# A change to a kernel

A Trainium2 kernel in Tile. Each change is traced through the code before it is run; then its result is given, and at the end why.

## The inputs

From the reference program:

~~~python
kernel_name = 'mk_seq_postln_d1_jaxref_r4_7253f3'
~~~

The reference program's inputs, by name, type and shape:

~~~text
L0_attn_x: float32 [8, 1024, 256]
L0_attn_Wq: float32 [256, 256]
L0_attn_bq: float32 [256]
L0_attn_Wk: float32 [256, 256]
L0_attn_bk: float32 [256]
L0_attn_Wv: float32 [256, 256]
L0_attn_bv: float32 [256]
L0_attn_Wo: float32 [256, 256]
L0_attn_bo: float32 [256]
L0_attn_ln_g: float32 [256]
L0_attn_ln_b: float32 [256]
L0_ffn_ln1_g: float32 [256]
L0_ffn_ln1_b: float32 [256]
L0_ffn_w1: float32 [1024, 256]
L0_ffn_b1: float32 [1024]
L0_ffn_ln2_g: float32 [1024]
L0_ffn_ln2_b: float32 [1024]
L0_ffn_w2: float32 [256, 1024]
L0_ffn_b2: float32 [256]
~~~

## The kernel

This version passes the check below.

~~~python
from contextlib import ExitStack
import concourse.bass as bass
import concourse.tile as tile
from concourse import mybir
from concourse.masks import make_identity
from concourse._compat import with_exitstack
F32 = mybir.dt.float32
I32 = mybir.dt.int32
F32R = mybir.dt.float32r
AF = mybir.ActivationFunctionType
ALU = mybir.AluOpType
AX = mybir.AxisListType
P = 128
EPS = 1e-5
XBUFS = 9
LAG = 6
RING = 10
ROUND = 12582912.0
@with_exitstack
def attn_ffn_postln_kernel(
    ctx: ExitStack,
    tc: tile.TileContext,
    x: bass.AP,
    wqkv: bass.AP,
    wo: bass.AP,
    w1: bass.AP,
    w2: bass.AP,
    rows: bass.AP,
    cols: bass.AP,
    out: bass.AP,
):
    nc = tc.nc
    B, N, C = x.shape
    HID = w1.shape[1]
    D = 16
    H = C // D
    KC = C // P
    HC = HID // P
    NT = N // P
    G = 4
    NB = NT // G
    TB = G * P
    const = ctx.enter_context(tc.tile_pool(name="const", bufs=1))
    xpool = ctx.enter_context(tc.tile_pool(name="xpool", bufs=XBUFS))
    small = ctx.enter_context(tc.tile_pool(name="small", bufs=4))
    big = ctx.enter_context(tc.tile_pool(name="big", bufs=1))
    ps = ctx.enter_context(tc.tile_pool(name="ps", bufs=2, space=bass.MemoryType.PSUM))
    wqkv_sb = const.tile([P, KC, 3 * C], F32, name="wqkv_sb")
    wo_sb = const.tile([P, KC, C], F32, name="wo_sb")
    t1 = const.tile([P, KC, HID], F32R, name="t1")
    t2 = const.tile([P, HC, C + 2], F32R, name="t2")
    rows_sb = const.tile([P, 3, C], F32, name="rows_sb")
    cols_sb = const.tile([P, cols.shape[1]], F32, name="cols_sb")
    blocks = [(b, g) for b in range(B) for g in range(NB)]
    xs = {}
    def of_block(dram, i):
        b, g = blocks[i]
        return dram[b].rearrange("(p t) c -> p t c", p=P)[:, g * G : (g + 1) * G, :]
    def load(i):
        if i < len(blocks):
            xs[i] = xpool.tile([P, G, C], F32, tag="x", name=f"x_{i}")
            nc.sync.dma_start(xs[i], of_block(x, i))
    w3 = wqkv.rearrange("(k p) o -> p k o", p=P)
    bkv = const.tile([P, 2 * KC], F32, name="bkv")
    b1 = const.tile([P, HC], F32, name="b1")
    load(0)
    nc.scalar.dma_start(wqkv_sb[:, :, C : 2 * C], w3[:, :, C : 2 * C])
    with nc.allow_non_contiguous_dma("vectors of 512 and 1024"):
        nc.gpsimd.dma_start(bkv, rows[C : 3 * C].rearrange("(i p) -> p i", p=P))
    nc.scalar.dma_start(wqkv_sb[:, :, 0:C], w3[:, :, 0:C])
    nc.gpsimd.dma_start(rows_sb[:, 0, :], rows[0:C].partition_broadcast(P))
    load(1)
    nc.scalar.dma_start(cols_sb, cols)
    nc.scalar.dma_start(wo_sb, wo.rearrange("(k p) o -> p k o", p=P))
    nc.scalar.dma_start(wqkv_sb[:, :, 2 * C :], w3[:, :, 2 * C :])
    nc.gpsimd.dma_start(
        rows_sb[:, 1:3, :].rearrange("p a c -> p (a c)"),
        rows[3 * C : 5 * C].partition_broadcast(P),
    )
    with nc.allow_non_contiguous_dma("vectors of 512 and 1024"):
        nc.gpsimd.dma_start(b1, rows[5 * C :].rearrange("(i p) -> p i", p=P))
    for i in range(2, XBUFS):
        load(i)
    bq_b, bo_b, b2_b = rows_sb[:, 0, :], rows_sb[:, 1, :], rows_sb[:, 2, :]
    ln_g, ln_b = cols_sb[:, 0:2], cols_sb[:, 2:4]
    ln1_g, ln1_b = cols_sb[:, 4:6], cols_sb[:, 6:8]
    ln2_g, ln2_b = cols_sb[:, 8:16], cols_sb[:, 16:24]
    ident = const.tile([P, P], F32, name="ident")
    make_identity(nc, ident)
    ones = const.tile([P, P], F32, name="ones")
    nc.vector.memset(ones, 1.0)
    mhalf = const.tile([P, 2 * G], F32, name="mhalf")
    nc.vector.memset(mhalf, -0.5)
    pick = const.tile([2, 2, P], F32, name="pick")
    for i in range(2):
        nc.vector.tensor_scalar(pick[:, i, :], ones[:2, :], ident[:2, i : i + 1], None, ALU.mult)
    mask = const.tile([P, P], F32, name="mask")
    nc.gpsimd.memset(mask, 1.0)
    mask3 = mask.rearrange("p (h d) -> p h d", d=D)
    nc.gpsimd.affine_select(
        out=mask3, in_=mask3, compare_op=ALU.is_ge, fill=0.0, base=0,
        pattern=[[-D, P // D], [0, D]], channel_multiplier=1,
    )
    nc.gpsimd.affine_select(
        out=mask3, in_=mask3, compare_op=ALU.is_ge, fill=0.0, base=D - 1,
        pattern=[[D, P // D], [0, D]], channel_multiplier=-1,
    )
    def finish_all(steps):
        while True:
            try:
                next(steps)
            except StopIteration as end:
                return end.value
    def power(v, name):
        n = v.shape[1]
        y = small.tile([P, 2 * G], F32, tag="ny", name=f"ny_{name}")[:, :n]
        t = small.tile([P, 2 * G], F32, tag="nt", name=f"nt_{name}")[:, :n]
        nc.gpsimd.tensor_tensor(y, v, mhalf[:, :n], ALU.pow)
        yield LAG
        nc.vector.tensor_tensor(t, y, y, ALU.mult)
        yield
        nc.vector.scalar_tensor_tensor(t, t, -0.5, v, ALU.mult, ALU.mult)
        yield
        nc.vector.scalar_tensor_tensor(y, t, 1.5, y, ALU.add, ALU.mult)
        return y
    gs1 = const.tile([P, KC], F32, name="gs1")
    inv2 = const.tile([P, 1], F32, name="inv2")
    bh = const.tile([P, HC], F32, name="bh")
    shift = const.tile([P, 1], F32, name="shift")
    gm = const.tile([P, HC], F32, name="gm")
    g2sum = const.tile([P, C], F32, name="g2sum")
    bout = const.tile([P, C], F32, name="bout")
    def quantise(w, t_sb, inv, name):
        n = w.shape[0] // P * w.shape[1]
        o = min(w.shape[1], 512)
        def pieces(what):
            for k in range(w.shape[0] // P):
                for c in range(0, w.shape[1], o):
                    piece = big.tile([P, TB], F32, tag="u", bufs=RING, name=f"{what}_{name}_{k}_{c}")
                    nc.sync.dma_start(piece[:, :o], w[k * P : (k + 1) * P, c : c + o])
                    yield k, c, piece[:, :o]
        def ahead(it):
            last = next(it)
            for piece in it:
                yield last
                last = piece
            yield last
        part = small.tile([P, 8], F32, tag="part", name=f"part_{name}")
        for i, (k, c, piece) in enumerate(ahead(pieces("wm"))):
            yield
            nc.vector.tensor_reduce(
                part[:, i : i + 1], piece, AX.X, ALU.add, apply_absolute_value=True
            )
        yield
        one = small.tile([P, 1], F32, tag="one", name=f"one_{name}")
        nc.vector.tensor_reduce(one, part[:, : n // o], AX.X, ALU.add)
        yield
        total = ps.tile([P, TB], F32, tag="tp", bufs=1, name=f"total_{name}")
        nc.tensor.matmul(total[:, 0:1], ones, one, start=True, stop=True)
        mean = small.tile([P, 1], F32, tag="mean", name=f"mean_{name}")
        nc.vector.tensor_scalar(mean, total[:, 0:1], 1.0 / (P * n), 1e-5, ALU.mult, ALU.max)
        scale = small.tile([P, 1], F32, tag="scale", name=f"scale_{name}")
        nc.vector.reciprocal(scale, mean)
        nc.vector.reciprocal(inv, scale)
        for k, c, piece in ahead(pieces("wq")):
            yield
            nc.vector.tensor_scalar(piece, piece, scale, 1.0, ALU.mult, ALU.min)
            nc.vector.tensor_scalar(piece, piece, -1.0, ROUND, ALU.max, ALU.add)
            nc.vector.tensor_scalar(t_sb[:, k, c : c + o], piece, ROUND, None, ALU.subtract)
    def rows_of(w, vecs, n, name):
        m = vecs(0).shape[1]
        pr = ps.tile([P, TB], F32, tag="tp", bufs=1, name=f"pr_{name}")
        for j in range(n):
            nc.tensor.matmul(pr[:m, :C], vecs(j), w(j), start=(j == 0), stop=(j == n - 1))
        row = big.tile([P, TB], F32, tag="u", bufs=RING, name=f"row_{name}")[:m, :C]
        nc.vector.tensor_copy(row, pr[:m, :C])
        yield
        pb = ps.tile([P, 2, C], F32, tag="tp", bufs=1, name=f"pb_{name}")
        for i in range(m):
            nc.tensor.matmul(
                pb[:, i, :], pick[:m, i, :], row, start=(i == 0), stop=(i == m - 1),
                skip_group_check=True,
            )
        return pb
    def prepare1():
        inv1 = const.tile([P, 1], F32, name="inv1")
        yield from quantise(w1, t1, inv1, "w1")
        nc.vector.tensor_scalar(gs1, ln1_g, inv1, None, ALU.mult)
        yield
        pb = ps.tile([P, TB], F32, tag="tp", bufs=1, name="pb1")
        for j in range(HC):
            for k in range(KC):
                nc.tensor.matmul(
                    pb[:, j : j + 1], t1[:, k, j * P : (j + 1) * P].bitcast(F32),
                    ln1_b[:, k : k + 1], start=(j == 0 and k == 0),
                    stop=(j == HC - 1 and k == KC - 1), skip_group_check=True,
                )
        nc.vector.scalar_tensor_tensor(bh, pb[:, 0:HC], inv1, b1, ALU.mult, ALU.add)
    def prepare2():
        yield from quantise(w2, t2, inv2, "w2")
        yield
        gb = cols_sb[:, 8:24].rearrange("p (v j) -> p v j", v=2)
        pg = yield from rows_of(
            lambda j: t2[:, j, :C].bitcast(F32), lambda j: gb[:, :, j], HC, "2"
        )
        nc.vector.tensor_copy(g2sum, pg[:, 0, :])
        nc.vector.scalar_tensor_tensor(bout, pg[:, 1, :], inv2, b2_b, ALU.mult, ALU.add)
        yield
        power = const.tile([P, HC], F32, name="power")
        nc.vector.tensor_scalar(
            power.bitcast(I32), ln2_g.bitcast(I32), -0x800000, None, ALU.bitwise_and
        )
        nc.vector.tensor_scalar(
            gm.bitcast(I32), ln2_g.bitcast(I32), 0x7FFFFF, 0x3F800000,
            ALU.bitwise_and, ALU.bitwise_or,
        )
        inv = const.tile([P, HC], F32, name="inv_gm")
        nc.vector.reciprocal(inv, gm)
        nc.vector.tensor_copy(t2[:, :, C], inv)
        nc.vector.tensor_tensor(t2[:, :, C + 1], inv, t2[:, :, C].bitcast(F32), ALU.subtract)
        for j in range(HC):
            if j % 2 == 0:
                yield
            nc.vector.tensor_scalar(
                t2[:, j, :C], t2[:, j, :C].bitcast(F32), power[:, j : j + 1], None, ALU.mult
            )
    rs2_all = const.tile([P, B * NT], F32, name="rs2_all")
    wo_c = const.tile([P, KC, C], F32, name="wo_c")
    crow = const.tile([P, C], F32, name="crow")
    def prepare0():
        yield
        pc = yield from rows_of(
            lambda k: wo_sb[:, k, :], lambda k: ln_b[:, k : k + 1], KC, "0"
        )
        nc.vector.tensor_tensor(crow, pc[:, 0, :], bo_b, ALU.add)
        yield
        pm = ps.tile([P, TB], F32, tag="tp", bufs=1, name="ps_mean")
        for k in range(KC):
            nc.vector.tensor_scalar(
                wo_c[:, k, :], wo_sb[:, k, :], ln_g[:, k : k + 1], None, ALU.mult
            )
            nc.tensor.matmul(
                pm[:, 0:C], ones, wo_c[:, k, :], start=(k == 0), stop=(k == KC - 1)
            )
        for k in range(KC):
            nc.vector.scalar_tensor_tensor(
                wo_c[:, k, :], pm[:, 0:C], -1.0 / C, wo_c[:, k, :], ALU.mult, ALU.add
            )
    order = ctx.enter_context(tc.manual_schedule())
    xT, q, qT, ekT, ek, pa = {}, {}, {}, {}, {}, {}
    es, mb, z, mx, a0, aT, sT, sm = {}, {}, {}, {}, {}, {}, {}, {}
    ys, mvo = {}, {}
    def x_of(i):
        return xs[i]
    def turned(dst, src, k, name):
        pt = ps.tile([P, TB], F32, tag="tp", bufs=1, name=name)
        for t in range(G):
            nc.tensor.transpose(pt[:, t * P : (t + 1) * P], src[:, t, k * P : (k + 1) * P], ident)
        nc.scalar.copy(dst, pt)
    def turn_x(i, k):
        if i >= len(blocks):
            return
        if k == 0:
            xT[i] = big.tile([P, KC, TB], F32, tag="xT", bufs=2, name=f"xT_{i}")
        turned(xT[i][:, k, :], x_of(i), k, f"ptx_{i}_{k}")
    def keys(i, c):
        b, g = blocks[i]
        if g == 0 and c == 0:
            mb[b] = small.tile([P, NB, KC], F32, tag="mb", name=f"mb_{b}")
            z[b] = small.tile([P, NB, KC], F32, tag="z", name=f"z_{b}")
        if c == 0:
            mx[i] = small.tile([P, KC], F32, tag="mx", name=f"mx_{i}")
            ekT[i] = []
        pk = ps.tile([P, TB], F32, tag="w", bufs=3, name=f"pk_{i}_{c}")
        for k in range(KC):
            nc.tensor.matmul(
                pk, wqkv_sb[:, k, C + c * P : C + (c + 1) * P], xT[i][:, k, :],
                start=(k == 0), stop=(k == KC - 1),
            )
        nc.vector.tensor_reduce(mx[i][:, c : c + 1], pk, AX.X, ALU.max)
        ekT[i].append(pk)
    def keys_bias(i):
        b, g = blocks[i]
        nb = small.tile([P, KC], F32, tag="nb", name=f"nb_{i}")
        nc.vector.tensor_tensor(mb[b][:, g, :], mx[i], bkv[:, 0:KC], ALU.add)
        more(1)
        nc.vector.tensor_tensor(nb, bkv[:, 0:KC], mb[b][:, g, :], ALU.subtract)
        mx[i] = nb
    def keys_exp(i):
        b, g = blocks[i]
        dst = big.tile([P, KC, TB], F32, tag="ekT", name=f"ekT_{i}")
        for c in range(KC):
            nc.scalar.activation(
                dst[:, c, :], ekT[i][c], AF.Exp, bias=mx[i][:, c : c + 1],
                accum_out=z[b][:, g, c : c + 1],
            )
        ekT[i] = dst
    def turn_keys(i, t):
        if t == 0:
            ek[i] = big.tile([P, G, C], F32, tag="ek", name=f"ek_{i}")
        pt = ps.tile([P, TB], F32, tag="tp", bufs=1, name=f"pte_{i}_{t}")
        for n in range(2):
            for c in range(KC):
                nc.tensor.transpose(
                    pt[:, (n * KC + c) * P : (n * KC + c + 1) * P],
                    ekT[i][:, c, (t + n) * P : (t + n + 1) * P], ident,
                )
        nc.scalar.copy(ek[i][:, t : t + 2, :].rearrange("p t c -> p (t c)"), pt)
    def queries(i, t):
        if t == 0:
            q[i] = big.tile([P, G, C], F32, tag="q", bufs=2, name=f"q_{i}")
        pq = ps.tile([P, 2, C], F32, tag="w", bufs=3, name=f"pq_{i}_{t}")
        for n in range(2):
            for k in range(KC):
                nc.tensor.matmul(
                    pq[:, n, :], xT[i][:, k, (t + n) * P : (t + n + 1) * P],
                    wqkv_sb[:, k, 0:C], start=(k == 0), stop=(k == KC - 1),
                )
        nc.vector.tensor_tensor(
            q[i][:, t : t + 2, :], pq, bq_b.unsqueeze(1).to_broadcast([P, 2, C]), ALU.add
        )
    def heads(i):
        return q[i].rearrange("p t (h d) -> p (t h) d", d=D)
    def queries_max(i):
        qm = small.tile([P, G * H], F32, tag="qm", bufs=2, name=f"qm_{i}")
        nc.vector.tensor_reduce(qm, heads(i), AX.X, ALU.max)
        nc.gpsimd.tensor_tensor(
            heads(i), heads(i), qm.unsqueeze(2).to_broadcast([P, G * H, D]), ALU.subtract
        )
    def queries_exp(i):
        nc.scalar.activation(heads(i), heads(i), AF.Exp)
    def queries_sum(i):
        rq = small.tile([P, G * H], F32, tag="rq", bufs=2, name=f"rq_{i}")
        nc.vector.tensor_reduce(rq, heads(i), AX.X, ALU.add)
        more(1)
        nc.vector.reciprocal(rq, rq)
        nc.gpsimd.tensor_tensor(
            heads(i), heads(i), rq.unsqueeze(2).to_broadcast([P, G * H, D]), ALU.mult
        )
    def turn_queries(i, k):
        if not 0 <= i < len(blocks):
            return
        if k == 0:
            qT[i] = big.tile([P, KC, TB], F32, tag="qT", bufs=2, name=f"qT_{i}")
        turned(qT[i][:, k, :], q[i], k, f"ptq_{i}_{k}")
    def keys_x(i, c):
        if c == 0:
            pa[i] = ps.tile([P, KC, C], F32, tag="w", bufs=3, name=f"pa_{i}")
        for t in range(G):
            nc.tensor.matmul(
                pa[i][:, c, :], ek[i][:, t, c * P : (c + 1) * P], x_of(i)[:, t, :],
                start=(t == 0), stop=(t == G - 1),
            )
    def blocks_sum(b):
        m = small.tile([P, KC], F32, tag="m", name=f"m_{b}")
        nc.vector.tensor_tensor(m, mb[b][:, 0, :], mb[b][:, 1, :], ALU.max)
        e = small.tile([P, NB, KC], F32, tag="e", name=f"e_{b}")
        more(1)
        nc.vector.tensor_tensor(
            e, mb[b], m.unsqueeze(1).to_broadcast([P, NB, KC]), ALU.subtract
        )
        nc.scalar.activation(e, e, AF.Exp)
        es[b] = e, m
    def blocks_weights(b):
        e, m = es[b]
        nc.vector.tensor_tensor(z[b], z[b], e, ALU.mult)
        more(1)
        nc.vector.tensor_tensor(m, z[b][:, 0, :], z[b][:, 1, :], ALU.add)
        more(1)
        nc.vector.reciprocal(m, m)
        more(1)
        nc.vector.tensor_tensor(e, e, m.unsqueeze(1).to_broadcast([P, NB, KC]), ALU.mult)
    def first_block(b):
        e, _ = es[b]
        for c in range(KC):
            nc.scalar.activation(
                a0[b][:, c, :], a0[b][:, c, :], AF.Copy, scale=e[:, 0, c : c + 1]
            )
    def second_block(b):
        e, _ = es[b]
        for c in range(KC):
            nc.vector.scalar_tensor_tensor(
                a0[b][:, c, :], pa[2 * b + 1][:, c, :], e[:, 1, c : c + 1], a0[b][:, c, :],
                ALU.mult, ALU.add,
            )
    def state_turn(b):
        pt = ps.tile([P, TB], F32, tag="tp", bufs=1, name=f"pta_{b}")
        for k in range(KC):
            for c in range(KC):
                nc.tensor.transpose(
                    pt[:, (k * KC + c) * P : (k * KC + c + 1) * P],
                    a0[b][:, c, k * P : (k + 1) * P], ident,
                )
        aT[b] = big.tile([P, KC, C], F32, tag="aT", name=f"aT_{b}")
        nc.scalar.copy(aT[b].rearrange("p k c -> p (k c)"), pt)
    def state_values(b):
        pst = ps.tile([P, TB], F32, tag="tp", bufs=1, name=f"pst_{b}")
        sT[b] = big.tile([P, KC, P], F32, tag="sT", name=f"sT_{b}")
        for c in range(KC):
            for k in range(KC):
                nc.tensor.matmul(
                    pst[:, c * P : (c + 1) * P],
                    wqkv_sb[:, k, 2 * C + c * P : 2 * C + (c + 1) * P],
                    aT[b][:, k, c * P : (c + 1) * P], start=(k == 0), stop=(k == KC - 1),
                )
        for c in range(KC):
            nc.vector.scalar_tensor_tensor(
                sT[b][:, c, :], pst[:, c * P : (c + 1) * P], bkv[:, KC + c : KC + c + 1],
                mask, ALU.add, ALU.mult,
            )
    def state_out(b, c):
        if c == 0:
            sm[b] = big.tile([P, KC, P + C], F32, tag="sm", name=f"sm_{b}")
        pm = ps.tile([P, TB], F32, tag="tp", bufs=1, name=f"psm_{b}_{c}")
        s0, m0 = (0, P) if c == 0 else (C, 0)
        nc.tensor.transpose(pm[:, s0 : s0 + P], sT[b][:, c, :], ident)
        nc.tensor.matmul(
            pm[:, m0 : m0 + C], sT[b][:, c, :], wo_c[:, c, :], start=True, stop=True
        )
        nc.scalar.copy(sm[b][:, c, :], pm[:, 0 : P + C])
    def attend(i, t):
        if not 0 <= i < len(blocks):
            return
        b, g = blocks[i]
        if t == 0:
            mvo[i] = small.tile([P, G, 2], F32, tag="mvo", name=f"mvo_{i}")
            ys[i] = big.tile([P, G, C], F32, tag="y", bufs=3, name=f"y_{i}")
        po = ps.tile([P, TB], F32, tag="w", bufs=3, name=f"po_{i}_{t}")
        for c in range(KC):
            nc.tensor.matmul(
                po[:, c * P : c * P + P + C], qT[i][:, c, t * P : (t + 1) * P],
                sm[b][:, c, :], start=(c == 0), stop=(c == KC - 1), skip_group_check=True,
            )
        o = big.tile([P, KC, P], F32, tag="o", bufs=4, name=f"o_{i}_{t}")
        nc.scalar.copy(o, po.rearrange("p (i c) -> p i c", c=P)[:, 0:4:3, :])
        nc.scalar.copy(ys[i][:, t, :], po[:, P : P + C])
        st = small.tile([P, 6], F32, tag="sto", name=f"sto_{i}_{t}")
        def rest():
            nc.vector.bn_stats(st, o.rearrange("p i c -> p (i c)"))
            yield
            nc.vector.bn_aggr(mvo[i][:, t, :], st)
        soon.append([rest(), 0])
    def norm(i):
        v = small.tile([P, 2 * NT], F32, tag="nv", name=f"nvo_{i}")[:, :G]
        nc.vector.tensor_scalar(v, mvo[i][:, :, 1], EPS, None, ALU.add)
        rs = yield from power(v, f"o_{i}")
        yield
        mv = small.tile([P, G, 2], F32, tag="mvy", name=f"mvy_{i}")
        for t in range(G):
            x_t = x_of(i)[:, t, :]
            nc.vector.scalar_tensor_tensor(
                x_t, ys[i][:, t, :], rs[:, t : t + 1], x_t, ALU.mult, ALU.add
            )
            yield
            st = small.tile([P, 6], F32, tag="st", name=f"st_y_{i}_{t}")
            nc.vector.bn_stats(st, x_t)
            yield
            nc.vector.bn_aggr(mv[:, t, :], st)
            yield
        v = small.tile([P, 2 * NT], F32, tag="nv", name=f"nvy_{i}")[:, : 2 * G]
        nc.vector.tensor_scalar(v[:, :G], mv[:, :, 1], EPS, None, ALU.add)
        yield
        nc.vector.tensor_scalar(v[:, G:], mv[:, :, 1], 1.0 + EPS, EPS * EPS, ALU.mult, ALU.add)
        rs = yield from power(v, f"y_{i}")
        yield
        sh = small.tile([P, G], F32, tag="shy", name=f"shy_{i}")
        nc.vector.scalar_tensor_tensor(sh, mv[:, :, 0], -1.0, rs[:, :G], ALU.mult, ALU.mult)
        rs2 = rs2_all[:, i * G : (i + 1) * G]
        yield
        nc.vector.tensor_tensor(rs2, rs[:, G:], rs[:, :G], ALU.mult)
        yield
        nc.vector.tensor_tensor(rs2, rs2, v[:, :G], ALU.mult)
        for t in range(G):
            applies.append((x_of(i)[:, t, :], sh[:, t : t + 1], rs[:, t : t + 1]))
    h0, hT, ph, u, sq, sums, sn, pf, mv, rs, sc, ms, zs = ({} for _ in range(13))
    def enter(i):
        h0[i] = big.tile([P, G, C], F32, tag="h0", name=f"h0_{i}")
        rs2 = rs2_all[:, i * G : (i + 1) * G]
        nc.gpsimd.tensor_tensor(
            h0[i], x_of(i), rs2.unsqueeze(2).to_broadcast([P, G, C]), ALU.mult
        )
        nc.gpsimd.dma_start(
            x_of(i), bout.unsqueeze(1).to_broadcast([P, G, C]), accum_op=ALU.add
        )
    def turn_input(i, k):
        if k == 0:
            hT[i] = [
                big.tile([P, KC, TB], F32R, tag="hT", bufs=2, name=f"hT_{i}_{n}") for n in range(2)
            ]
        pt = ps.tile([P, TB], F32, tag="tp", bufs=1, name=f"pth_{i}_{k}")
        for t in range(G):
            nc.tensor.transpose(
                pt[:, t * P : (t + 1) * P], h0[i][:, t, k * P : (k + 1) * P], ident
            )
        gain, (hi, lo) = gs1[:, k : k + 1], hT[i]
        nc.scalar.activation(hi[:, k, :], pt, AF.Copy, scale=gain)
        nc.vector.scalar_tensor_tensor(
            lo[:, k, :], pt, gain, hi[:, k, :].bitcast(F32), ALU.mult, ALU.subtract
        )
    held = small.tile([P, HC], F32, tag="held", bufs=1, name="held")
    def make_shift():
        one = small.tile([P, 1], F32, tag="one", name="one_shift")
        nc.scalar.activation(held, bh, AF.Gelu, accum_out=one)
        pk = ps.tile([P, TB], F32, tag="tp", bufs=1, name="pshift")
        nc.tensor.matmul(pk[:, 0:1], ones, one, start=True, stop=True)
        nc.vector.tensor_scalar(shift, pk[:, 0:1], -1.0 / HID, None, ALU.mult)
    def hidden(n):
        i, j = n // HC, n % HC
        ph[n] = ps.tile([P, TB], F32, tag="ph", bufs=2, name=f"ph_{n}")
        for s in range(2):
            for k in range(KC):
                nc.tensor.matmul(
                    ph[n], t1[:, k, j * P : (j + 1) * P], hT[i][s][:, k, :],
                    start=(s == 0 and k == 0), stop=(s == 1 and k == KC - 1),
                )
        nc.scalar.activation(ph[n], ph[n], AF.Gelu, bias=bh[:, j : j + 1])
        u[n] = big.tile([P, 2, TB], F32R, tag="u", bufs=RING, name=f"u_{n}")
        nc.scalar.activation(u[n][:, 0, :], ph[n], AF.Copy, scale=gm[:, j : j + 1])
        if n == 0:
            make_shift()
        if j == 0:
            sums[i] = big.tile([P, 2, TB], F32, tag="sums", name=f"sums_{i}")
        if j % 2 == 0:
            sq[i] = sums[i] if j == 0 else big.tile(
                [P, 2, TB], F32, tag="sq", bufs=2, name=f"sq_{n}"
            )
        nc.scalar.activation(sq[i][:, j % 2, :], ph[n], AF.Square, bias=shift)
    def lower(n):
        i, j = n // HC, n % HC
        nc.vector.scalar_tensor_tensor(
            u[n][:, 1, :], ph[n], gm[:, j : j + 1], u[n][:, 0, :].bitcast(F32),
            ALU.mult, ALU.subtract,
        )
        if j % 2 == 1 and j > 1:
            nc.gpsimd.dma_start(sums[i], sq[i], accum_op=ALU.add)
    def sum_halves(i):
        nc.gpsimd.dma_start(sums[i][:, 0, :], sums[i][:, 1, :], accum_op=ALU.add)
    def sum_squares(i):
        pq = ps.tile([P, G, P], F32, tag="tp", bufs=1, name=f"psq_{i}")
        for t in range(G):
            nc.tensor.transpose(pq[:, t, :], sums[i][:, 0, t * P : (t + 1) * P], ident)
        sn[i] = small.tile([P, G], F32, tag="sn", name=f"sn_{i}")
        nc.vector.tensor_reduce(sn[i], pq, AX.X, ALU.add)
    def product(n, m):
        i, j = n // HC, n % HC
        if j == 0:
            pf[i] = [
                ps.tile([P, C + 2], F32, tag="pf", bufs=2, name=f"pf_{i}_{2 * m + t}")
                for t in range(2)
            ]
        for t in range(2):
            for s in range(2):
                nc.tensor.matmul(
                    pf[i][t], u[n][:, s, (2 * m + t) * P : (2 * m + t + 1) * P], t2[:, j, :],
                    start=(j == 0 and s == 0), stop=(j == HC - 1 and s == 1),
                )
        if j == HC - 1:
            if m == 0:
                zs[i] = big.tile([P, G, C + 2], F32, tag="z", name=f"z_{i}")
            for t in range(2):
                nc.scalar.copy(zs[i][:, 2 * m + t, :], pf[i][t])
    def scales(i):
        if i == 0:
            mv[-1] = small.tile([P, G, 2], F32, tag="mvf", name="mvf_none")
            nc.vector.memset(mv[-1], 1.0)
        v = small.tile([P, 2 * G], F32, tag="nv", name=f"nv_f_{i}")
        nc.vector.tensor_scalar(v[:, :G], mv[i - 1][:, :, 1], EPS, None, ALU.add)
        yield
        total = small.tile([P, G], F32, tag="total", name=f"total_{i}")
        nc.vector.tensor_reduce(total, zs[i][:, :, C : C + 2], AX.X, ALU.add)
        yield
        dev = small.tile([P, G], F32, tag="dev", name=f"dev_{i}")
        nc.vector.tensor_scalar(dev, total, 1.0 / HID, shift, ALU.mult, ALU.add)
        yield
        nc.vector.scalar_tensor_tensor(dev, dev, -1.0, dev, ALU.mult, ALU.mult)
        yield
        nc.vector.scalar_tensor_tensor(
            v[:, G:], sn[i], 1.0 / HID, dev, ALU.mult, ALU.add
        )
        yield
        nc.vector.tensor_scalar(v[:, G:], v[:, G:], EPS, EPS, ALU.add, ALU.max)
        rs[i] = yield from power(v, f"f_{i}")
        yield
        sc[i] = small.tile([P, G], F32, tag="sc", name=f"sc_{i}")
        nc.vector.tensor_scalar(sc[i], rs[i][:, G:], inv2, None, ALU.mult)
        yield
        ms[i] = small.tile([P, G], F32, tag="ms", name=f"ms_{i}")
        nc.vector.scalar_tensor_tensor(ms[i], total, -1.0 / HID, sc[i], ALU.mult, ALU.mult)
    def rest(i):
        yield from scales(i)
        if i > 0:
            finish(i - 1, rs[i][:, :G])
        mv[i] = small.tile([P, G, 2], F32, tag="mvf", name=f"mvf_{i}")
        for t in range(G):
            x_t = x_of(i)[:, t, :]
            yield
            nc.vector.scalar_tensor_tensor(
                x_t, zs[i][:, t, :C], sc[i][:, t : t + 1], x_t, ALU.mult, ALU.add
            )
            yield
            nc.vector.scalar_tensor_tensor(x_t, g2sum, ms[i][:, t : t + 1], x_t, ALU.mult, ALU.add)
        for t in range(G):
            st = small.tile([P, 6], F32, tag="st", name=f"st_f_{i}_{t}")
            yield
            nc.vector.bn_stats(st, x_of(i)[:, t, :])
            yield
            nc.vector.bn_aggr(mv[i][:, t, :], st)
        if i == len(blocks) - 1:
            yield
            v = small.tile([P, 2 * NT], F32, tag="nv", name="nv_last")[:, :G]
            nc.vector.tensor_scalar(v, mv[i][:, :, 1], EPS, None, ALU.add)
            finish(i, (yield from power(v, "last")))
    def finish(i, rs):
        sh = small.tile([P, G], F32, tag="sh", name=f"sh_{i}")
        nc.vector.scalar_tensor_tensor(sh, mv[i][:, :, 0], -1.0, rs, ALU.mult, ALU.mult)
        for t in range(G):
            x_t = x_of(i)[:, t, :]
            nc.gpsimd.tensor_scalar(
                x_t, x_t, rs[:, t : t + 1], sh[:, t : t + 1], ALU.mult, ALU.add
            )
        nc.sync.dma_start(of_block(out, i), x_of(i))
        load(i + XBUFS)
    def preparations():
        yield from prepare0()
        yield from prepare1()
        yield from prepare2()
    prep, applies = preparations(), []
    soon, behind, later = [], [], []
    low = []
    def more(n):
        for _ in range(n):
            done = False
            for queue in (soon, behind, later):
                while queue and not done:
                    steps, wait = queue[0]
                    if wait > 0:
                        break
                    wait = next(steps, soon)
                    if wait is soon:
                        queue.pop(0)
                        continue
                    queue[0][1] = wait or 0
                    done = True
                if done:
                    break
            passed()
    def passed():
        for queue in (soon, behind, later):
            if queue:
                queue[0][1] -= 1
    def apply(n):
        for _ in range(n):
            if applies:
                x_t, sh, rs = applies.pop(0)
                nc.scalar.activation(x_t, x_t, AF.Identity, bias=sh, scale=rs)
    STEP = """
        H q0 m H q2 qm m H A k0 m st0 H A k1 kb m H A st1 m p H A m st2 tq0 m H A st3 m p H A tq1 m p
        tx0 m A ke qe bs a0 m tx1 p A m en te0 a1 m qs bw B m te2 B m B x0 m B a2 m B ti0 B m
        x1 cr m B a3 m sq ti1 B m
    """.split()
    def step(i):
        real = i < len(blocks)
        b, g = i // NB, i % NB
        state = g == 0 and 0 < b <= B
        n = i - 4
        parts = {
            what: iter(range(n * HC, (n + 1) * HC)) if 0 <= n < len(blocks) else iter(())
            for what in "HAB"
        }
        for what in STEP:
            if what == "H":
                for c in parts["H"]:
                    hidden(c)
                    if low:
                        lower(low.pop())
                    low.append(c)
                    break
            elif low:
                lower(low.pop())
            if what in ("A", "B"):
                for c in parts[what]:
                    product(c, "AB".index(what))
                    if what == "B" and c % HC == HC - 1:
                        behind.append([rest(n), 0])
                    break
            elif what == "m":
                more(4)
                next(prep, None)
            elif what == "p":
                apply(1)
            elif what in ("q0", "q2") and real:
                queries(i, int(what[1]))
            elif what == "qm" and real:
                queries_max(i)
            elif what == "qe" and real:
                queries_exp(i)
            elif what == "qs" and real:
                queries_sum(i)
            elif what in ("k0", "k1") and real:
                keys(i, int(what[1]))
            elif what == "kb" and real:
                keys_bias(i)
            elif what == "ke" and real:
                keys_exp(i)
            elif what == "bs" and real and g == 1:
                blocks_sum(b)
            elif what == "bw" and real and g == 1:
                blocks_weights(b)
            elif what in ("te0", "te2") and real:
                turn_keys(i, int(what[2]))
            elif what in ("x0", "x1") and real:
                keys_x(i, int(what[1]))
            elif what == "cr" and real:
                if g == 0:
                    a0[b] = big.tile([P, KC, C], F32, tag="a0", bufs=2, name=f"a0_{b}")
                    nc.scalar.copy(a0[b], pa[i])
                else:
                    first_block(b)
                    second_block(b)
                nc.gpsimd.dma_start(
                    x_of(i), crow.unsqueeze(1).to_broadcast([P, G, C]), accum_op=ALU.add
                )
            elif what in ("tx0", "tx1"):
                turn_x(i + 1, int(what[2]))
            elif what in ("tq0", "tq1"):
                turn_queries(i - 1, int(what[2]))
            elif what == "st0" and state:
                state_turn(b - 1)
            elif what == "st1" and state:
                state_values(b - 1)
            elif what in ("st2", "st3") and state:
                state_out(b - 1, int(what[2]) - 2)
            elif what in ("a0", "a1", "a2", "a3"):
                attend(i - 2, int(what[1]))
            elif what == "en" and 0 <= i - 3 < len(blocks):
                while later:
                    more(1)
                apply(2 * G)
                enter(i - 3)
            elif what in ("ti0", "ti1") and 0 <= i - 3 < len(blocks):
                turn_input(i - 3, int(what[2]))
            elif what == "sq" and 0 <= n < len(blocks):
                sum_halves(n)
                sum_squares(n)
        if 0 <= i - 2 < len(blocks):
            later.append([norm(i - 2), 0])
        if i == 3:
            for _ in prep:
                pass
    turn_x(0, 0)
    turn_x(0, 1)
    for i in range(len(blocks) + 4):
        step(i)
    while soon or behind or later:
        more(1)
_OUT_SHAPE = (8, 1024, 256)
def kernel(**inputs):
    import numpy as _np
    import concourse.bacc as _bacc
    import concourse.tile as _tile
    from concourse import mybir as _mybir
    from concourse.bass_utils import run_bass_kernel_spmd as _run
    a = {name: _np.asarray(v) for name, v in inputs.items()}
    at = {name[len("L0_attn_"):]: v for name, v in a.items() if name.startswith("L0_attn_")}
    ff = {name[len("L0_ffn_"):]: v for name, v in a.items() if name.startswith("L0_ffn_")}
    laid = {
        "x": at["x"],
        "wqkv": _np.concatenate([at["Wq"].T, at["Wk"].T, at["Wv"].T], axis=1),
        "wo": at["Wo"].T,
        "w1": ff["w1"].T,
        "w2": ff["w2"].T,
        "rows": _np.concatenate([at["bq"], at["bk"], at["bv"], at["bo"], ff["b2"], ff["b1"]]),
        "cols": _np.concatenate(
            [at["ln_g"], at["ln_b"], ff["ln1_g"], ff["ln1_b"], ff["ln2_g"], ff["ln2_b"]]
        ).reshape(-1, 128).T,
    }
    nc = _bacc.Bacc("TRN2", target_bir_lowering=False, num_devices=1)
    arrays, args = {}, []
    for name, v in laid.items():
        v = _np.ascontiguousarray(v)
        arrays[f"in_{name}_dram"] = v
        args.append(nc.dram_tensor(f"in_{name}_dram", v.shape, _mybir.dt.from_np(v.dtype), kind="ExternalInput").ap())
    args.append(nc.dram_tensor("out_0_dram", _OUT_SHAPE, _mybir.dt.float32, kind="ExternalOutput").ap())
    with _tile.TileContext(nc) as tc:
        attn_ffn_postln_kernel(tc, *args)
    r = _run(nc, [arrays], core_ids=[0])
    return r.results[0]["out_0_dram"]
~~~

## The check

Each version is built for the chip and then run in the instruction-level simulator with its race detector on. The run must end, and the outputs must be finite and agree with the reference within bounds. A version can fail by a data race, a semaphore race, a deadlock, NaN or inf, wrong values, a read of memory that it has not written, or a refusal by the build. The simulator fills memory that was never written with NaN and refuses most reads of bytes that still belong to an earlier tile. Tile gives a tile its slot at its first write; tiles of one tag take their slots in the order in which the code first writes them, while other ready work may be reordered; a deadlock over slots is found when the kernel is built.

## Change 1, to the kernel above

~~~diff
--- before.py
+++ after.py
@@ -556,6 +556,8 @@
                 )
         if j == HC - 1:
             if m == 0:
+                while behind:
+                    more(1)
                 zs[i] = big.tile([P, G, C + 2], F32, tag="z", name=f"z_{i}")
             for t in range(2):
                 nc.scalar.copy(zs[i][:, 2 * m + t, :], pf[i][t])
@@ -654,9 +656,9 @@
                 x_t, sh, rs = applies.pop(0)
                 nc.scalar.activation(x_t, x_t, AF.Identity, bias=sh, scale=rs)
     STEP = """
-        H q0 m H q2 qm m H A k0 m st0 H A k1 kb m H A st1 m p H A m st2 tq0 m H A st3 m p H A tq1 m p
-        tx0 m A ke qe bs a0 m tx1 p A m en te0 a1 m qs bw B m te2 B m B x0 m B a2 m B ti0 B m
-        x1 cr m B a3 m sq ti1 B m
+        H q0 m H q2 qm m H A k0 m st0 sq H A k1 kb m H A st1 m p H A m st2 H A tq0 st3 m p H A m
+        ke bs tx0 m a0 A m tq1 a1 p A m tx1 a2 m te0 qe B m B te2 m B x0 m qs bw en p B a3 m B ti0 B m
+        x1 cr m B ti1 B m sh
     """.split()
     def step(i):
         real = i < len(blocks)
@@ -680,8 +682,6 @@
             if what in ("A", "B"):
                 for c in parts[what]:
                     product(c, "AB".index(what))
-                    if what == "B" and c % HC == HC - 1:
-                        behind.append([rest(n), 0])
                     break
             elif what == "m":
                 more(4)
@@ -739,9 +739,11 @@
                 enter(i - 3)
             elif what in ("ti0", "ti1") and 0 <= i - 3 < len(blocks):
                 turn_input(i - 3, int(what[2]))
-            elif what == "sq" and 0 <= n < len(blocks):
+            elif what == "sh" and 0 <= n < len(blocks):
                 sum_halves(n)
-                sum_squares(n)
+            elif what == "sq" and 0 < n <= len(blocks):
+                sum_squares(n - 1)
+                behind.append([rest(n - 1), 0])
         if 0 <= i - 2 < len(blocks):
             later.append([norm(i - 2), 0])
         if i == 3:
@@ -749,7 +751,7 @@
                 pass
     turn_x(0, 0)
     turn_x(0, 1)
-    for i in range(len(blocks) + 4):
+    for i in range(len(blocks) + 5):
         step(i)
     while soon or behind or later:
         more(1)
~~~

### Trace

1. The diff, hunk by hunk.
 - `product`: at j = 7, m = 0, a `while behind: more(1)` runs before `zs[i]` (tag "z", `big`, 1 buffer) is created.
 - `STEP`: `sq` moves to just after `st0`; `ke`, `bs`, `tq`, `a*`, `qe`, `qs`, `bw`, `en`, `ti1` move; a new last token `sh` appears. PSUM tags "tp" and "w" change order.
 - `step`: the append of `rest(n)` after the last B goes.
 - `step`: `sh` does `sum_halves(n)`; `sq` now does `sum_squares(n - 1)` and queues `rest(n - 1)`, for 0 < n <= 16.
 - Loop: 21 trips in place of 20.

2. Constants: B=8, N=1024, C=256, HID=1024 give KC=2, HC=8, G=4, NB=2 and 16 blocks. Token counts in the new STEP are eight H, eight A (six on the first line, two on the second) and eight B (six and two), so every hidden tile and both product halves still run.

3. Does the drain loop end? `rest` yields None or LAG=6; each `more(1)` either advances a generator or reaches `passed()`, which lowers the waits. `rest` calls `finish`, which calls `load`, and neither calls `more`, so no generator is re-entered. The `soon` entries are finite as well. The loop ends after a bounded number of turns.

4. Is z safe with one buffer? `rest(n-1)` is queued at `sq` in step n+4, and its last `zs[n-1]` read is emitted before the drain at the eighth A ends. Only afterwards does `nc.scalar.copy(zs[i][:, 2 * m + t, :], pf[i][t])` write z_n. Readers of the old tile precede the new tile in the code. At n = 0, `behind` is empty.

5. The tail: in trip i=20, n=16, `sq` gives `sum_squares(15)` and `rest(15)`; `parts` are empty, `real` is false, i-2=18 and i-3=17 are out of range. The final `while soon or behind or later` empties the queues. For x, `finish(i)` now comes during step i+6, and `load(i + 9)` is needed by `turn_x` in step i+8, so `xs` has its key in time.

6. Now sums, whose reader moved across a step. The tile is `big.tile([P, 2, TB], F32, tag="sums", ...)` in a pool with `bufs=1`, and no `bufs` is given, so there is one slot. It is created in `hidden` at j=0 and first written by `nc.scalar.activation(sq[i][:, j % 2, :], ph[n], AF.Square, bias=shift)`, since `sq[i]` is `sums[i]` there. Before the change, `sq` ended the same step and read sums_n before the next step's first H.

7. Trip by hand, step 4 (n=0): H writes sums_0, the pair sums go into it by accumulating DMA, and `sh` at the end folds its halves. `sq` does nothing, because 0 < 0 is false. No read of sums_0 by `sum_squares` has been emitted yet.

8. Step 5 (n=1): the first token is H. `hidden(8)` emits four matmuls into ph_8, then Gelu, the u copy, and the Square into sums_1. That Square needs the only slot, still held by sums_0. The remaining accessors of sums_0 are `nc.tensor.transpose(pq[:, t, :], sums[i][:, 0, ...], ident)` in `sum_squares(0)`, emitted at `sq`, after three H, one A, `k0` and `st0`. A tile is released only when all its accessors are done, so sums_1 waits on work that stands later in the code.

9. Can the transposes overtake? The body runs under `tc.manual_schedule()`, whose name says that the code's order is kept; its body is not printed. Under code order, TensorE issues the matmuls of hidden(8), q0, hidden(9), q2, hidden(10), and only then reaches psq_0. Tag "ph" has 2 slots: ph_8 and ph_9 take both, and ph_10 needs ph_8 released. One reader of ph_8 is the stalled Square. Under code order, Gelu of ph_9 on ScalarE is stuck behind that Square too.

10. The cycle: Square(8) waits for the release of sums_0; that needs psq_0's transposes; these stand behind hidden(10)'s matmuls on TensorE; those need ph_8's slot; that needs Square(8). TensorE's reorder window, per the Trainium skill's TensorE page, only pulls weight loads ahead, while matmuls stay in program order, so the hardware does not break the cycle. Only a scheduler free to lift the transposes above hidden(10) could do so: psq_0 needs `sum_halves(0)`, already emitted, and tag "tp", whose previous users do not depend on Square(8). The manual schedule speaks against that.

11. Could the slot be rewritten early instead, giving stale data? That needs a release before the last accessor, which Tile's release rule excludes; the wait is what remains.

12. Remaining moves. Tag "w" (3 slots): pk_0 and pk_1 are consumed by `ke` before a0, a1, a2; pa from x0 lives across a3 with one po, so two slots are in use. Tag "qT": `tq1` precedes the next step's attends. `sm`: `st2` and `st3` precede `a0`, and the earlier batch's readers ended in the step before. `ekT` is written by `ke` ahead of `te0`. `qe` precedes `qs`, which precedes the next step's `tq0`. `bs` and `bw` precede `cr`. `en` drains `later` and applies 8 before `enter`, with `ti0` after it. hT's old readers are H tokens earlier in the step. These hold in code order.

13. Weighing: the z tile received an explicit drain, but the equally single-buffered sums tile is first written at the first H, ahead of the moved read of its predecessor. In code order that closes a slot cycle in step 5, found when the kernel is built. The one doubt is whether the manual schedule may reorder. The forecast is a deadlock.

Verdict before the run: it deadlocks (chance of passing: 9 in 100).

### Result

The version deadlocked.

~~~text
DeadlockException: Deadlock detected!
Tile sums_1_1237 (needed by I-1238, InstActivation from kernel.py::527) is waiting for a slot of tag 'sums' of pool 'big' (bufs=1); all of that tag's slots are held by sums_0_864.
Tile ph_10_1273 (needed by I-1274, InstMatmult from kernel.py::512) is waiting for a slot of tag 'ph' of pool 'ps' (bufs=2); all of that tag's slots are held by ph_8_1229, ph_9_1252.
If the tiles on a line above must be live at the same time, raise bufs= for their tag or give some of them another tag.
  line 786, in kernel: with _tile.TileContext(nc) as tc:
~~~

## Trying a fix

Steps 8 to 10 already found it: `sums_1_1237` waits for the slot of `sums_0_864` (bufs=1), while `ph_10_1273` waits behind `ph_8_1229` and `ph_9_1252`. The moved `sq` needs two sums tiles live. A second slot supplies this and keeps the delayed `sum_squares`.

~~~diff
--- before.py
+++ after.py
@@ -520,5 +520,5 @@
             make_shift()
         if j == 0:
-            sums[i] = big.tile([P, 2, TB], F32, tag="sums", name=f"sums_{i}")
+            sums[i] = big.tile([P, 2, TB], F32, tag="sums", bufs=2, name=f"sums_{i}")
         if j % 2 == 0:
             sq[i] = sums[i] if j == 0 else big.tile(
~~~

sums_n now needs only sums_(n-2), whose transposes were emitted at `sq` one step earlier, so no write waits on later code. Tags ph, w, tp, pf and z also release in code order. The slot adds 4096 bytes per partition: the SBUF tiles sum to about 206400 bytes before and 210496 after, against roughly 212992 usable. That narrow margin is the main risk, followed by a race or ordering fault that the deadlock hid. Chance of passing: 87 in 100.

The patched version passed the check.

The pass confirms that the second `sums` slot removes the cycle and that the tiles still fit; it does not prove the forecast's byte totals, nor how the patched version behaves on a chip, where it was not run. The patch cures the fault for the check without added order. It gives up 4096 bytes per partition, and no part of the change. The code shows no other place with this slip.

## Why change 1 failed

The rule is Tile's: a tile gets its slot at its first write, and the slot is free again only after all accessors of the tile that held it. Before the change, `sq` stood in the same step as the tile's writes, so the last reader preceded the next step's first `H` and one slot was enough. Now the last reader of `sums_0` stands after the first write of `sums_1`, and on TensorE behind the matmuls of `hidden(10)`, which wait for that same write's activation to give up `ph_8`. In this order, with two `ph` slots, one `sums` slot closes the cycle.

On a chip. The build stops while the instructions are being ordered, so no program exists and nothing reaches a chip.

The trace in hindsight. The forecast of the deadlock was right, and by the true cause: steps 8, 9 and 10 decided it and hold. Steps 9 and 10 rested on `tc.manual_schedule()`, whose body is not printed; the result settles that the scheduler did not lift the transposes above `hidden(10)`. The patched version keeps the `z` drain and the token moves of steps 4 and 12, and its pass agrees with those steps under this check, though no run tested each of them alone.

To carry over. When a tile's last reader moves into the next trip of a software pipeline, compare its place with the first write of the tile that takes over its slot. If the read comes later in the code, follow whether anything ahead of the read waits for that write; a slot for both tiles, or a read kept ahead of the write, avoids the cycle.
